# A change to a kernel

A Trainium2 kernel in raw Bass. Each change is traced through the code before it is run; then its result is given, and at the end why.

## The inputs

From the reference program:

~~~python
kernel_name = 'mk_lm_tower_d1_tok_ids768_r4_a3f2ce'
~~~

The reference program's inputs, by name, type and shape:

~~~text
x: int32 [8, 256]
L0_tok_emb: float32 [8000, 192]
L0_tok_Wq: float32 [64, 192]
L0_tok_bq: float32 [192]
L0_tok_Wk: float32 [64, 192]
L0_tok_bk: float32 [192]
L0_tok_Wv: float32 [64, 192]
L0_tok_bv: float32 [192]
L0_tok_Wf: float32 [192, 192]
L0_tok_bf: float32 [192]
L0_tok_g1: float32 [192]
L0_tok_b1: float32 [192]
L0_tok_g2: float32 [192]
L0_tok_b2: float32 [192]
L0_attn_Wq: float32 [192, 192]
L0_attn_Wk: float32 [192, 192]
L0_attn_Wv: float32 [192, 192]
L0_attn_Wo: float32 [192, 192]
L0_attn_proj: float32 [64, 16]
L0_ffn_ln1_g: float32 [192]
L0_ffn_ln1_b: float32 [192]
L0_ffn_qkv_w: float32 [192, 576]
L0_ffn_qkv_b: float32 [576]
L0_ffn_proj_w: float32 [192, 192]
L0_ffn_proj_b: float32 [192]
L0_ffn_ln2_g: float32 [192]
L0_ffn_ln2_b: float32 [192]
L0_ffn_gate_w: float32 [192, 8]
L0_ffn_w1: float32 [8, 192, 768]
L0_ffn_b1: float32 [8, 768]
L0_ffn_w2: float32 [8, 768, 192]
L0_ffn_b2: float32 [8, 192]
~~~

## The kernel

This version passes the check below. Parts that the changes do not touch are left out, as marked.

~~~python
from contextlib import ExitStack
import numpy as np
import concourse.bass as bass
from concourse import mybir
F32 = mybir.dt.float32
BF16 = mybir.dt.bfloat16
I32 = mybir.dt.int32
ALU = mybir.AluOpType
ACT = mybir.ActivationFunctionType
AX = mybir.AxisListType.X
B, S, D, V = 8, 256, 192, 8000
T = B * S
H, HD = 12, 16
G, J = 3, 4
DC = D // 3
C1 = D - 128
M = 64
E, HID = 8, 768
HT = HID // 128
NT = T // 128
# ... lines 21 to 26 stand in the diff
BN_EPS, LN_EPS, RF_EPS = 1e-5, 1e-5, 1e-4
class Chain:
    def __init__(self, eng, sem):
        self.eng, self.sem, self.base, self.k = eng, sem, 0, 0
    def put(self, ins):
        ins.then_inc(self.sem, 1)
        self.k += 1
    def wait(self):
        self.eng.wait_ge(self.sem, self.base + self.k)
    def link(self, ins):
        self.put(ins)
        self.wait()
# ... lines 39 to 46 left out
def build(nc, a, out):
    with ExitStack() as ctx:
        def sb(name, shape, dt=F32):
            return ctx.enter_context(nc.sbuf_tensor(name, shape, dt))
        def sem(name):
            return ctx.enter_context(nc.semaphore(name))
        PS = ctx.enter_context(nc.psum_tensor("PS", [128, 8, CH], F32))
        ident = sb("ident", [128, 128])
        half_ones = sb("half_ones", [128, 2, 2, HD])
        head_mask = sb("head_mask", [128, J])
# ... lines 57 to 62 stand in the diff
        tok_wk = sb("tok_wk", [128, G, J, 32])
        tok_wv = sb("tok_wv", [C1 + 1, D])
        tok_qb = sb("tok_qb", [128, G])
        tok_kb = sb("tok_kb", [128, G])
        tok_wf0 = sb("tok_wf0", [128, D])
        tok_wf1 = sb("tok_wf1", [C1 + 1, D])
# ... lines 69 to 91 left out
        gate0 = sb("gate0", [128, E])
        gate1 = sb("gate1", [C1, E])
        w1_0 = sb("w1_0", [128, E, HID])
        w1_1_all = sb("w1_1_all", [128, E, HID])
        w1_1 = w1_1_all[0:C1]
        w2_s = sb("w2_s", [128, E, HT, D])
        b1_s = sb("b1_s", [128, E, HT])
        b2_s = sb("b2_s", [E, D])
        tok_idx = sb("tok_idx", [128, NT], I32)
        idx_a = sb("idx_a", [128, NT], I32)
        idx_b = sb("idx_b", [128, NT], I32)
        rows = sb("rows", [128, NT, D])
        hT0 = sb("hT0", [128, T])
        hT1 = sb("hT1", [C1 + 1, T])
        nT0 = sb("nT0", [128, T])
        nT1 = sb("nT1", [C1 + 1, T])
        xT0 = sb("xT0", [128, T])
        xT1 = sb("xT1", [C1, T])
        oT0, oT1 = nT0, nT1
# ... lines 111 to 113 left out
        def carve(n, dt=F32):
            flat = w2_s[:].rearrange("p e t d -> p (e t d)")[:, carved[0]:carved[0] + n]
            carved[0] += n
            assert carved[0] <= E * HT * D
# ... lines 118 to 128 left out
        KP, QP = (early[:, n * FW:(n + 1) * FW].rearrange("p (t h m) -> p t h m", t=QT_, h=H) for n in range(2))
        QPT = early[:, 2 * FW:3 * FW].rearrange("p (t q n) -> p t q n", t=QT_, n=128)
        QK = early[:, 3 * FW:4 * FW].rearrange("p (g k q) -> p g k q", g=G, k=2)
        rsum = carve(S)
        on = carve(S)
        stats = sb("stats", [128, 2, NCH, 6])
# ... lines 135 to 143 stand in the diff
        fsub = sb("fsub", [128, 2, QT_, H])
        stab = sb("stab", [H, 1])
        stab_d = sb("stab_d", [H, H])
        CTX = carve(H * (HD + 1)).rearrange("p (q h d) -> p q h d", q=H // 2, h=2)
        oinv = sb("oinv", [128, QT_, H])
# ... lines 149 to 159 stand in the diff
            bn_var bn_root bn1_done ffn_ps lnm_ps ln_cent ln_sq lnv_ps ln_root ln_norm ln_aff
# ... lines 161 to 173 stand in the diff
            return w.rearrange("c (g j d) -> c g j d", g=G, j=J)
        heads = []
        for w, src, lo, n, r0 in ((tok_wq, a["L0_tok_Wq"], 0, DC, 0), (tok_wk, a["L0_tok_Wk"], 0, DC, DC),
                                  (rf_wq0, a["L0_attn_Wq"], 0, 128, 0), (rf_wq1, a["L0_attn_Wq"], 128, C1, 0),
                                  (rf_wk0, a["L0_attn_Wk"], 0, 128, 0), (rf_wk1, a["L0_attn_Wk"], 128, C1, 0)):
            for g in range(G):
# ... lines 180 to 192 left out
        def cols(t, k, v):
# ... lines 194 to 205 left out
        plain += cols(bn_g, 0, a["L0_tok_g1"]) + cols(bn_b, 0, a["L0_tok_b1"])
        plain += cols(bn_g, 1, a["L0_tok_g2"]) + cols(bn_b, 1, a["L0_tok_b2"])
        plain += cols(ln_g, 0, a["L0_ffn_ln1_g"]) + cols(ln_b, 0, a["L0_ffn_ln1_b"])
        plain += cols(ln_g, 1, a["L0_ffn_ln2_g"]) + cols(ln_b, 1, a["L0_ffn_ln2_b"])
        moe = [(w1_0[:], a["L0_ffn_w1"][:, 0:128, :].rearrange("e c n -> c e n")),
               (b1_s[:], a["L0_ffn_b1"].rearrange("e (t p) -> p e t", p=128)),
               (b2_s[:], a["L0_ffn_b2"])]
        late = [(w1_1, a["L0_ffn_w1"][:, 128:D, :].rearrange("e c n -> c e n"))]
        late += [(w2_s[:, e], a["L0_ffn_w2"][e].rearrange("(t p) d -> p t d", p=128)) for e in range(E)]
# ... lines 215 to 218 left out
        def _(sp):
            for dst, src in consts:
                sp.dma_start(dst[:], src).then_inc(s["const_in"], 16)
            sp.dma_start(tok_kb[:], a["c_kones"]).then_inc(s["pad_done"], 16)
            sp.dma_start(ff_kb[:], a["c_kones"]).then_inc(s["pad_done"], 16)
            for dst, src in plain:
                sp.dma_start(dst, src).then_inc(s["weights_in"], 16)
            sp.wait_ge(s["pad_done"], 32)
            sp.wait_ge(s["pool_set"], MEMSETS)
            for dst, src in heads:
# ... lines 229 to 239 stand in the diff
            k = 0
            for t in zeroed:
                nc.gpsimd.memset(t[:], 0.0).then_inc(s["pool_set"], 1)
                k += 1
            for t, v in ((mean_w[:], 1.0 / D), (ones12[:], 1.0), (eps_t[:], BN_EPS), (VA, 0.0), (QM, 0.0), (VB, 1.0), (rmax, 0.0), (half_ones[:], 0.0),
                         (half_ones[:, 0, 0], 1.0), (half_ones[:, 1, 1], 1.0),
                         (hT1[C1:, :], 1.0), (nT1[C1:, :], 1.0), (CTX, 0.0),
# ... lines 247 to 252 left out
            for t in range(NT):
                pool.indirect_dma_start(rows[:, t, :], None, a["L0_tok_emb"],
                                        bass.IndirectOffsetOnAxis(ap=idx_a[:, t:t + 1], axis=0)).then_inc(rows_in[t // QT_], 16)
            def then(value, name):
                pool.wait_ge(s[name], value)
                pool.sem_inc(s["pool_turn"], 1)
            def copy_in(src0, src1, b, slot):
                cols = bass.ds(b * S, S)
                nc.gpsimd.tensor_copy(in0[:, slot, :], src0[:, cols]).then_inc(s["in_ready"], 1)
                nc.gpsimd.tensor_copy(in1[:, slot, :], src1[:, cols]).then_inc(s["in_ready"], 1)
            def attention(src0, src1, s0):
                def turn(c, i):
                    then(3 * s0 + 18 * i + (3 * c + 2), "qkv_ev")
                    nc.gpsimd.tensor_copy(QTb[:, c % 2, :], QT[:, c % 2, :]).then_inc(s["cast_done"], 1)
                    nc.gpsimd.tensor_tensor(KMb[:, c % 2], KT[:, c % 2, :][:, None, :].broadcast_to([128, J, S]),
                                            head_mask[:, :, None].broadcast_to([128, J, S]), ALU.mult)\
                      .then_inc(s["cast_done"], 1)
                    if c % G == 0 and c // G + 1 < B:
# ... lines 271 to 274 left out
                with pool.Fori(0, 3) as i:
# ... lines 276 to 279 left out
            with pool.Fori(0, LAYERS) as l:
                then(l + 1, "h_ready")
                attention(hT0, hT1, l * STEPS)
            pool.wait_ge(s["ln_norm"], 2 * NCH)
            with pool.Fori(0, B) as b:
                then(b * 2 + 1, "rf_done")
# ... lines 286 to 303 stand in the diff
                if b >= 4:
                    pe.wait_ge(s["emb_ev"], 2 * (b - 3))
                for t in range(QT_):
                    pe.transpose(PS[:, 2 * (b % 4), 128 * t:128 * t + 128], rows[:, QT_ * b + t, 0:128], ident[:])
                    last = pe.transpose(PS[0:C1, 2 * (b % 4) + 1, 128 * t:128 * t + 128], rows[:, QT_ * b + t, 128:D],
                                        ident[:])
                last.then_inc(s["emb_ps"], 1)
            def proj(c, step, wq, wk, batch2):
# ... lines 312 to 317 left out
                for w, lo in ((wq, 0), (wk, S)):
                    for n, (wt, ch) in enumerate(w):
# ... lines 320 to 322 left out
            def proj_v(c, step, wv):
# ... lines 324 to 329 left out
                for t in range(QT_):
                    for n, (wt, ch) in enumerate(wv):
# ... lines 332 to 367 left out
            def weigh(c, step):
# ... lines 369 to 372 left out
                for n in range(2 * QT_):
                    hh, t = n // QT_, n % QT_
                    for lo in (0, 64):
                        for pr in range(2):
                            j = 2 * pr + hh
                            w = half_ones[:, hh].rearrange("p h d -> p (h d)") if lo else VA[:, c % G, t, j, :]
                            last = pe.matmul(PS[lo + 32 * pr:lo + 32 * pr + 32, 7, 0:S], w,
                                             P[:, 2 * (c % 2) + j // 2, j % 2, t, :], start=n == 0, stop=n == 2 * QT_ - 1,
                                             skip_group_check=True)
# ... lines 382 to 412 left out
            def linear(w0, w1, x0, x1, done):
                for c in range(NCH):
                    cs = slice(CH * c, CH * c + CH)
# ... lines 416 to 419 left out
            def layer_norm(x0, x1, y0, y1, n, src_ready=None):
                if src_ready:
                    pe.wait_ge(s[src_ready[0]], src_ready[1])
                for c in range(NCH):
                    cs = slice(CH * c, CH * c + CH)
                    pe.matmul(PS[:, c, :], mean_w[:], x0[:, cs], start=True, stop=False)
                    pe.matmul(PS[:, c, :], mean_w[0:C1, :], x1[0:C1, cs], start=False, stop=True).then_inc(s["lnm_ps"], 1)
                for c in range(NCH):
                    pe.wait_ge(s["ln_sq"], 2 * (n * NCH + c + 1))
# ... lines 429 to 439 left out
            with pe.Fori(0, B) as b:
                pe.wait_ge(s["in_ready"], b * 2 + IN0 + 2)
                pe.wait_ge(s["rf_done"], b * 2 + 1)
                for t in range(QT_):
                    ts = slice(128 * t, 128 * t + 128)
# ... lines 445 to 456 left out
                for k in range(2):
                    for t in range(QT_):
                        for g in range(G):
                            at = (k * QT_ + t) * H + J * g
# ... lines 461 to 487 left out
                for t, bank0 in enumerate((1, 3)):
                    for p in range(H // 2):
                        last = pe.transpose(PS[:, bank0 + p // 4, 128 * (p % 4):128 * (p % 4) + 128],
                                            QP[:, t, 2 * p:2 * p + 2, :].rearrange("p h m -> p (h m)"), ident[:])
# ... lines 492 to 500 left out
                for t in range(QT_):
                    pe.transpose(PS[:, 6, 128 * t:128 * t + 128], ob[:, t, 0:128], ident[:])
                    last = pe.transpose(PS[0:C1, 6, S + 128 * t:S + 128 * t + 128], ob[:, t, 128:D], ident[:])
                last.then_inc(s["rf_oT"], 1)
                pe.wait_ge(s["rf_oTev"], b * 2 + 2)
                for k, (lo, n) in enumerate(((0, 128), (128, C1))):
# ... lines 507 to 509 left out
            pe.wait_ge(s["rf_done"], 2 * B + 1)
            layer_norm(hT0, hT1, xT0, xT1, 1)
            pe.wait_ge(s["ln_norm"], 2 * 2 * NCH)
            layer_norm(xT0, xT1, nT0, nT1, 2)
            pe.wait_ge(s["ln_aff"], 2 * NCH)
            attention(LAYERS * STEPS, B * LAYERS + B, [(ff_wq0, 0), (ff_wq1, 1)], [(ff_wk0, 0), (ff_wk1, 1)],
# ... lines 516 to 518 left out
            pe.wait_ge(s["x2_done"], 2 * NCH)
            layer_norm(xT0, xT1, nT0, nT1, 3)
            pe.wait_ge(s["moe_in"], 16 * (len(moe) + len(late)))
            pe.wait_ge(s["ln_aff"], 4 * NCH)
            for c in range(NCH):
                cs = slice(CH * c, CH * c + CH)
                pe.matmul(PS[0:E, c, :], gate0[:], nT0[:, cs], start=True, stop=False)
                pe.matmul(PS[0:E, c, :], gate1[:], nT1[0:C1, cs], start=False, stop=True).then_inc(s["lg_ps"], 1)
            pe.wait_ge(s["lg_ev"], NCH)
# ... lines 528 to 573 stand in the diff
                nc.scalar.copy(hT0[:, S * b:S * b + S], PS[:, 2 * (b % 4), 0:S]).then_inc(s["emb_ev"], 1)
                nc.scalar.copy(hT1[0:C1, S * b:S * b + S], PS[0:C1, 2 * (b % 4) + 1, 0:S]).then_inc(s["emb_ev"], 1)
            def exps(c, step, scale):
                for h in range(2):
                    act.wait_ge(s["st_ps"], 2 * step + (h + 1))
                    nc.scalar.activation(P[:, 2 * (c % 2) + h].rearrange("p j t q -> p (j t q)"),
                                         PS[:, 2 * h:2 * h + 2, :].rearrange("p b q -> p (b q)"), ACT.Exp,
                                         scale=scale).then_inc(s["p_ready"], 1)
            def qkv(c, step, func, qb, kb):
                g = c % G
                act.wait_ge(s["proj_ps"], step + 1)
                nc.scalar.activation(QT[:, c % 2, :], PS[:, 6, 0:S], func, bias=qb[:, g:g + 1]).then_inc(s["qkv_ev"], 1)
                nc.scalar.activation(KT[:, c % 2, :], PS[:, 6, S:2 * S], func, bias=kb[:, g:g + 1]).then_inc(s["qkv_ev"], 1)
                act.wait_ge(s["v_ps"], step + 1)
                v = VA[:, g].rearrange("p t (q h) d -> p (t q) (h d)", h=2)
                nc.scalar.activation(bass.AP(tensor=v.tensor, offset=v.offset, ap=[v.ap[0], v.ap[1], [48, 2], [1, HD]]),
                                     PS[:, 5, 0:128].rearrange("p (t h d) -> p t h d", h=2, d=HD), func)\
                  .then_inc(s["qkv_ev"], 1)
            def attention(s0, func, qb, kb, scale):
                def turn(c, i):
                    step = s0 + 6 * i + c
                    exps(c, step, scale)
# ... lines 596 to 601 left out
                with act.Fori(0, 3) as i:
# ... lines 603 to 606 left out
            def layer_norm(y0, y1, n, aff=None):
                for c in range(NCH):
                    cs = slice(CH * c, CH * c + CH)
                    act.wait_ge(s["ln_cent"], 2 * (n * NCH + c + 1))
                    if c >= 2:
                        act.wait_ge(s["lnv_ps"], n * NCH + c - 1)
                    nc.scalar.activation(sq[:, c % 2, 0, :], y0[:, cs], ACT.Square).then_inc(s["ln_sq"], 1)
                    nc.scalar.activation(sq[0:C1, c % 2, 1, :], y1[0:C1, cs], ACT.Square).then_inc(s["ln_sq"], 1)
                for c in range(NCH):
                    act.wait_ge(s["lnv_ps"], n * NCH + c + 1)
                    if c >= 2:
                        act.wait_ge(s["ln_norm"], 2 * (n * NCH + c - 1))
                    nc.scalar.activation(rstd[:, c % 2, :], PS[:, 4 + c, :], ACT.Sqrt, bias=eps_t[:, 0:1])\
                      .then_inc(s["ln_root"], 1)
                if aff is not None:
                    for c in range(NCH):
                        cs = slice(CH * c, CH * c + CH)
                        act.wait_ge(s["ln_norm"], 2 * (n * NCH + c + 1))
                        nc.scalar.activation(y0[:, cs], y0[:, cs], ACT.Identity, bias=ln_b[:, aff, 0:1],
                                             scale=ln_g[:, aff, 0:1]).then_inc(s["ln_aff"], 1)
                        nc.scalar.activation(y1[0:C1, cs], y1[0:C1, cs], ACT.Identity, bias=ln_b[0:C1, aff, 1:2],
                                             scale=ln_g[0:C1, aff, 1:2]).then_inc(s["ln_aff"], 1)
            act.wait_ge(s["weights_in"], WEIGHTS_IN)
            with act.Fori(0, LAYERS) as l:
                attention(l * STEPS, ACT.Relu, tok_qb, tok_kb, float(D) ** -0.5)
                for n in range(2):
                    act.wait_ge(s["bn_var"], l * 4 + 2 * (n + 1))
                    nc.scalar.activation(bn_s[:, 2, :], mv[:, :, 1], ACT.Sqrt, bias=eps_t[:, 0:1])\
                      .then_inc(s["bn_root"], 1)
            layer_norm(nT0, nT1, 0)
            with act.Fori(0, B) as b:
                act.wait_ge(s["rf_v"], b + 1)
                nc.scalar.copy(VB[:, :, :, 0:HD], PS[:, 7, 0:QT_ * D].rearrange("p (t h d) -> p t h d", t=QT_, h=H))\
                  .then_inc(s["rf_vev"], 1)
                for g, bank in enumerate((6, 3, 4)):
                    act.wait_ge(s["rf_qk"], b * 3 + (g + 1))
                    for dst, func in ((QK, ACT.Copy), (SQ, ACT.Square)):
                        nc.scalar.activation(dst[:, g].rearrange("p k q -> p (k q)"), PS[:, bank, :], func,
                                             scale=float(HD) ** -0.25).then_inc(s["rf_qkev"], 1)
                for k, X in enumerate((KP, QP)):
# ... lines 647 to 650 left out
                for k in range(2):
                    nc.scalar.copy(CTX[64 * k:64 * k + 64, :, k, :],
                                   PS[64 * k:64 * k + 64, 0, 0:204].rearrange("p (q h d) -> p q h d", h=2, d=HD + 1)[:, :, k, :])\
                      .then_inc(s["rf_ctxev"], 1)
                for t, bank0 in enumerate((1, 3)):
                    act.wait_ge(s["rf_qpT"], b * 2 + (t + 1))
                    nc.scalar.copy(QPT[:, t].rearrange("p q n -> p (q n)"),
# ... lines 658 to 660 left out
                nc.scalar.copy(obT0[:], PS[:, 6, 0:S]).then_inc(s["rf_oTev"], 1)
                nc.scalar.copy(obT1[:], PS[0:C1, 6, S:2 * S]).then_inc(s["rf_oTev"], 1)
            layer_norm(xT0, xT1, 1)
            layer_norm(nT0, nT1, 2, 0)
            attention(LAYERS * STEPS, ACT.Identity, ff_qb, ff_kb, float(HD) ** -0.5)
            layer_norm(nT0, nT1, 3, 1)
# ... lines 667 to 693 stand in the diff
            ch.link(ts_(idx_b[:], tok_idx[:], 0, V, ALU.is_lt, ALU.mult))
            ch.link(tt(idx_b[:], idx_b[:], tok_idx[:], ALU.add))
            ts_(idx_a[:], idx_b[:], 0, V - 1, ALU.max, ALU.min).then_inc(s["idx_ready"], 1)
            for b in range(B):
                dve.wait_ge(rows_in[b], 32)
                r = rows[:, QT_ * b:QT_ * b + QT_, :]
                if b > 0:
                    dve.wait_ge(s["emb_sum"], b)
                ch.link(tt(ob[:], r, pos[:], ALU.add))
                tt(r, r, ob[:], ALU.add).then_inc(s["emb_sum"], 1)
            dve.wait_ge(s["emb_ev"], 2 * B)
            dve.sem_inc(s["h_ready"], 1)
            def maxima(c, step):
                for j in range(J):
                    dve.wait_ge(s["smax_ps"], 4 * step + (j + 1))
                    nc.vector.tensor_reduce(rmax[:, :, j, HD], PS[:, 4 + j % 2, :].rearrange("p (t k) -> p t k", t=QT_),
                                            AX, ALU.max).then_inc(s["smax_red"], 1)
                dve.wait_ge(s["mT_ps"], step + 1)
                for j in range(J):
                    r = slice(32 * j, 32 * j + 32)
                    tt(QM[r, c % 2, j, :], QT[r, c % 2, :], PS[r, 4, 0:S], ALU.subtract).then_inc(s["aug_done"], 1)
            def normalise(c, step, b, add):
                g = c % G
                lo, cols = 64 * (g % 2), bass.ds(b * S, S)
                rs = slice(lo, lo + 64)
                dve.wait_ge(s["av_ps"], step + 1)
                ch.link(nc.vector.reciprocal(rsum[0:64, :], PS[64:128, 7, 0:S]))
                if add:
                    dst = (hT0, hT1)[g // 2][rs, cols]
                    ch.link(tt(on[rs, :], PS[0:64, 7, 0:S], rsum[0:64, :], ALU.mult))
                    tt(dst, dst, on[rs, :], ALU.add).then_inc(s["o_done"], 1)
                else:
                    tt((oT0, oT1)[g // 2][rs, cols], PS[0:64, 7, 0:S], rsum[0:64, :], ALU.mult).then_inc(s["o_done"], 1)
            def attention(s0, add):
                def turn(c, i):
# ... lines 729 to 731 left out
                    if c > 0:
                        normalise(c - 1, step - 1, 2 * i + (c - 1) // G, add)
# ... lines 734 to 745 left out
            def batch_norm(n, done, roots):
                for c in range(NCH):
                    cs = slice(CH * c, CH * c + CH)
# ... lines 749 to 754 left out
                scale, shift, part = bn_s[:, 0, :], bn_s[:, 1, :], bn_s[:, 2, :]
# ... lines 756 to 763 left out
            def add_linear(x0, x1, ps, at):
                for c in range(NCH):
                    cs = slice(CH * c, CH * c + CH)
                    dve.wait_ge(s[ps], at + (2 * c + 2))
                    for k, (x, n) in enumerate(((x0, 128), (x1, C1))):
                        yield tt(x[0:n, cs], x[0:n, cs], PS[0:n, 2 * c + k, :], ALU.add)
            def layer_norm(x0, x1, y0, y1, n):
                for c in range(NCH):
                    cs = slice(CH * c, CH * c + CH)
                    dve.wait_ge(s["lnm_ps"], n * NCH + c + 1)
                    tt(y0[:, cs], x0[:, cs], PS[:, c, :], ALU.subtract).then_inc(s["ln_cent"], 1)
                    tt(y1[0:C1, cs], x1[0:C1, cs], PS[0:C1, c, :], ALU.subtract).then_inc(s["ln_cent"], 1)
                for c in range(NCH):
                    cs = slice(CH * c, CH * c + CH)
                    dve.wait_ge(s["ln_root"], n * NCH + c + 1)
                    ch.link(nc.vector.reciprocal(rstd[:, c % 2, :], rstd[:, c % 2, :]))
                    tt(y0[:, cs], y0[:, cs], rstd[:, c % 2, :], ALU.mult).then_inc(s["ln_norm"], 1)
                    tt(y1[0:C1, cs], y1[0:C1, cs], rstd[0:C1, c % 2, :], ALU.mult).then_inc(s["ln_norm"], 1)
# ... lines 782 to 795 left out
            with dve.Fori(0, B) as b:
# ... lines 797 to 805 left out
                nc.vector.tensor_reduce(flat[1], dd[1], AX, ALU.max).then_inc(s["rf_fmax"], 1)
                dve.wait_ge(s["rf_stT"], b + 1)
                ch.link(nc.vector.tensor_reduce(stab[:], PS[0:H, 7, 0:S], AX, ALU.max))
                ts_(stab_d[:], ident[0:H, 0:H], stab[:, 0:1], None, ALU.mult).then_inc(s["rf_std"], 1)
# ... lines 810 to 814 left out
                for k, X in ((1, KP), (0, QP)):
                    tt(X.rearrange("p t h m -> p (t h) m"), dd[k], wide(sub[k]), ALU.subtract).then_inc(s["rf_sub"], 1)
                for n, X in enumerate((KP, QP)):
                    dve.wait_ge(s["rf_exp"], b * 2 + (n + 1))
                    v = X.rearrange("p t h m -> p (t h m)")
                    ts_(v, v, RF_EPS, None, ALU.add).then_inc(s["rf_eps"], 1)
# ... lines 821 to 823 left out
                ch.link(nc.vector.reciprocal(oi, o[:, :, HD]))
                ch.link(tt(ob[:].rearrange("p t (h d) -> p (t h) d", d=HD), o[:, :, 0:HD],
                           oi[:, :, None].broadcast_to([128, QT_ * H, HD]), ALU.mult))
                dve.sem_inc(s["rf_o"], 1)
                dve.wait_ge(s["rf_y"], b + 1)
                for k, (x, n) in enumerate(((hT0, 128), (hT1, C1))):
                    dst = x[0:n, bass.ds(b * S, S)]
                    tt(dst, dst, PS[0:n, 7, S * k:S * k + S], ALU.add).then_inc(s["rf_done"], 1)
                ch.leave(mark, B)
            dve.wait_ge(s["rf_done"], 2 * B + 1)
            layer_norm(hT0, hT1, xT0, xT1, 1)
            dve.wait_ge(s["ln_norm"], 2 * 2 * NCH)
            layer_norm(xT0, xT1, nT0, nT1, 2)
            attention(LAYERS * STEPS, False)
            for ins in add_linear(xT0, xT1, "xp_ps", 0):
                ins.then_inc(s["x2_done"], 1)
            dve.wait_ge(s["x2_done"], 2 * NCH)
            layer_norm(xT0, xT1, nT0, nT1, 3)
            tt(hT0[:], hT0[:], xT0[:], ALU.add).then_inc(s["res_done"], 1)
            tt(hT1[0:C1, :], hT1[0:C1, :], xT1[:], ALU.add).then_inc(s["res_done"], 1)
            def by_token(v):
                return v[:, :, None].broadcast_to([128, NT, E])
            numbers = expert_no[:, None, :].broadcast_to([128, NT, E])
            dve.wait_ge(s["lgT_ps"], 1)
            ch.link(nc.vector.tensor_copy(lg[:].rearrange("p t e -> p (t e)"), PS[:, 4, 0:NT * E]))
            logits = lg[:]
            for n in range(2):
                top, first, pick = gs[:, n, :], gs[:, 3, :], gt[:, 3 + n]
                ch.link(nc.vector.tensor_reduce(top, logits, AX, ALU.max))
                ch.link(tt(gt[:, 0], logits, by_token(top), ALU.is_equal))
                ch.link(stt(gt[:, 1], gt[:, 0], -float(2 * E), numbers, ALU.mult, ALU.add))
                ch.link(nc.vector.tensor_reduce(first, gt[:, 1], AX, ALU.min))
                ch.link(tt(pick, gt[:, 1], by_token(first), ALU.is_equal))
# ... lines 857 to 863 stand in the diff
            ch.link(tt(gs[:, 5, :], gs[:, 2, :], gs[:, 4, :], ALU.mult))
# ... lines 865 to 882 stand in the diff
    ho = np.zeros((128, J), np.float32)
    kones = np.zeros((128, G), np.float32)
    for j in range(J):
        ho[32 * j:32 * j + HD, j] = 0.5
        kones[32 * j + HD, :] = 1
    c["c_head_ones"], c["c_kones"] = ho, kones
    p, i = np.meshgrid(np.arange(S), np.arange(D // 2))
    pe = np.zeros((S, D), dtype=np.float32)
# ... lines 891 to 896 stand in the diff
    import concourse.bacc as bacc
    from concourse.bass_utils import run_bass_kernel_spmd
    nc = bacc.Bacc("TRN2", target_bir_lowering=False, num_devices=1)
    arrays, aps = {}, {}
    given = {n: np.ascontiguousarray(v) for n, v in inputs.items()}
    given["c_projT"] = np.ascontiguousarray(given["L0_attn_proj"].T)
    given.update(constants())
    for name, v in given.items():
# ... lines 905 to 907 left out
        aps[name] = nc.dram_tensor(f"in_{name}", v.shape, mybir.dt.from_np(v.dtype), kind="ExternalInput").ap()
    out = nc.dram_tensor("out_0", (B, S, D), F32, kind="ExternalOutput").ap()
# ... lines 910 to 912 left out
~~~

## The check

Each version is built for the chip and then run in the instruction-level simulator with its race detector on. The run must end, and the outputs must be finite and agree with the reference within bounds. A version can fail by a data race, a semaphore race, a deadlock, NaN or inf, wrong values, a read of memory that it has not written, or a refusal by the build. The simulator fills memory that was never written with NaN and refuses most reads of bytes that still belong to an earlier tile. The race detector takes semaphore waits and drains, with what follows from them, as order. Queue order serves between TensorE's matmuls and transposes, except in the row-tile case below; on another engine it does not order a compute instruction's write after an earlier compute instruction's read, whatever the distance. It also counts as data races, when nothing orders them, two engines on one PSUM bank and 32-partition quadrant, reads included; two matmuls from different row tiles of one tiling mode into one bank and quadrant; and two Pool instructions in which different Q7 cores both read or both write the same 16 partitions, the cores being counted from each operand's start partition. A wait on an engine's compute instruction covers its earlier compute instructions. Most reads of SBUF or PSUM bytes last written under another tensor's name are refused, padding included.

## Change 1, to the kernel above

~~~diff
--- before.py
+++ after.py
@@ -21,6 +21,11 @@
 QT_ = S // 128
 CH = 512
 NCH = T // CH
+TK = 2
+TILES = TK * NT + E - 1
+UN = 6
+TURNS = (TILES - TILES % UN) // UN
+ROW = D + 2
 LAYERS = 2
 LAYER_LINKS = 84
 STEPS = B * G
@@ -57,6 +62,10 @@
         head_ones = sb("head_ones", [128, J])
         pos = sb("pos", [128, QT_, D])
         expert_no = sb("expert_no", [128, E])
+        upper = sb("upper", [128, 128])
+        ones = sb("ones", [128, 128])
+        token_no = sb("token_no", [128, NT], I32)
+        marks = sb("marks", [128, NT + TILES])
         mean_w = sb("mean_w", [128, 128])
         ones12 = sb("ones12", [H, 128])
         tok_wq = sb("tok_wq", [128, G, J, 32])
@@ -135,9 +144,9 @@
         mv = sb("mv", [128, 2, 2])
         eps_t = sb("eps_t", [128, 1])
         bn_s = sb("bn_s", [128, 3, 2])
-        HB = sb("HB", [128, 2, HT, CH])
-        sq = HB[:, 1, 0:4].rearrange("p (k c) q -> p k c q", k=2)
-        rstd = HB[:, 1, 4:6]
+        HB = sb("HB", [128, 2 * HT * CH])
+        sq = HB[:, 6 * CH:10 * CH].rearrange("p (k c q) -> p k c q", k=2, q=CH)
+        rstd = HB[:, 10 * CH:12 * CH].rearrange("p (k q) -> p k q", q=CH)
         SQ = carve(G * 2 * S).rearrange("p (g k q) -> p g k q", g=G, k=2)
         VB = carve(QT_ * H * (HD + 1)).rearrange("p (t h d) -> p t h d", t=QT_, h=H)
         fmax = sb("fmax", [128, 2, QT_, H])
@@ -149,11 +158,32 @@
         ob = carve(QT_ * D).rearrange("p (t d) -> p t d", t=QT_)
         obT0 = carve(S)
         obT1 = carve(S)[0:C1]
-        lgT, gatesT = (HB[0:E, 0].rearrange("p m q -> p (m q)")[:, 0:T], HB[0:E, 1].rearrange("p m q -> p (m q)")[:, 0:T])
+        lgT, gatesT = HB[0:E, 0:T], xT1[0:E, :]
         lg = sb("lg", [128, NT, E])
         gt = sb("gt", [128, 6, NT, E])
         gs = sb("gs", [128, 6, NT])
-        gT_b = sb("gT_b", [E, S])
+        def area(t, at, *dims):
+            n = int(np.prod(dims))
+            names = " ".join(f"d{k}" for k in range(len(dims)))
+            return t[:, at:at + n].rearrange(f"p ({names}) -> p {names}", **{f"d{k}": v for k, v in enumerate(dims)})
+        XR = area(HB, 0, NT, ROW)
+        RUN = NT * ROW
+        run = [area(HB, RUN + k * (8 + NT) * E, 8 + NT, E) for k in range(2)]
+        more = area(HB, RUN + 2 * (8 + NT) * E, E, NT)
+        told = HB[0:1, RUN + 1024:RUN + 1024 + TILES * E].rearrange("p (n e) -> p n e", e=E)
+        erun = sb("erun", [128, 2, 8 + E + 1])
+        count = sb("count", [128, E])
+        slot = sb("slot", [128, TK, NT], I32)
+        tile_f = sb("tile_f", [1, TILES])
+        tile_e = sb("tile_e", [1, TILES], I32)
+        W1S = [area(xT0, 0, 2, HID), area(HB, RUN, 2, HID)]
+        XT = area(xT0, 2 * HID, 2, 2, 128)
+        XL = area(HB, RUN + 2 * HID, UN, ROW)
+        HD_ = area(nT0, 0, 2, HT, 128)
+        YS = area(nT0, 2 * HID, 2, D)
+        B1S = sb("B1S", [128, 2, HT])
+        slots_d = nc.dram_tensor("slots_d", (TILES * 128, ROW), F32).ap()
+        sums_d = nc.dram_tensor("sums_d", (T + 128, D), F32).ap()
         names = """const_in weights_in moe_in pad_done out_done
             idx_ready pool_set pool_turn dve_step emb_sum emb_ps emb_ev h_ready
             in_ready proj_ps v_ps qkv_ev cast_done smax_ps smax_red mT_ps aug_done st_ps p_ready av_ps o_done
@@ -161,13 +191,16 @@
             rf_v rf_vev rf_qk rf_qkev rf_diag rf_diagev rf_dd rf_fmax rf_stT rf_std rf_stb rf_sub rf_exp rf_eps rf_ctx rf_ctxev
             rf_qpT rf_qpTev rf_out rf_o rf_oT rf_oTev rf_y rf_done
             xp_ps x2_done res_done lg_ps lg_ev lgT_ps gate_arg gate_exp gates_done gT_ps gT_ev
-            fin_in fin_ps fin_cp fin_ev up_ps hid_ready down_ps y_done""".split()
+            picks_done count_ps slots_done meta_done xr_ps xr_ev scatter_a scatter_b fill_done tile_e_done
+            sum_ps sum_ev sums_in w1_in xt_ps xt_ev l1_ps hid_ready y_ps y_scaled y_added""".split()
         s = {n: sem(n) for n in names}
         rows_in = [sem(f"rows_in{b}") for b in range(B)]
+        tile_in = [sem(f"tile_in{c}") for c in range(UN)]
         ctx.enter_context(nc.allow_non_contiguous_dma(reason="small vectors laid onto partitions once"))
         block = ctx.enter_context(nc.Block())
         consts = [(ident, a["c_ident"]), (head_mask, a["c_head_mask"]), (head_ones, a["c_head_ones"]),
                   (pos, a["c_pos"].rearrange("(t p) d -> p t d", p=128)), (expert_no, a["c_expert_no"]),
+                  (upper, a["c_upper"]), (ones, a["c_ones"]), (token_no, a["c_token_no"]), (marks, a["c_marks"]),
                   (tok_idx, a["x"].rearrange("b (t p) -> p (b t)", p=128))]
         pads = []
         def by_head(w):
@@ -229,11 +262,30 @@
                 sp.dma_start(dst, src).then_inc(s["weights_in"], 16)
             for dst, src in moe:
                 sp.dma_start(dst, src).then_inc(s["moe_in"], 16)
+            sp.dma_start(slots_d.rearrange("(n p) c -> p n c", p=128),
+                         a["c_empty"][:, None, :].broadcast_to([128, TILES, ROW])).then_inc(s["fill_done"], 16)
+            sp.dma_start(sums_d[T:], a["c_empty"][:, 0:D]).then_inc(s["fill_done"], 16)
             sp.wait_ge(s["o_done"], (LAYERS + 1) * STEPS)
             for dst, src in late:
                 sp.dma_start(dst, src).then_inc(s["moe_in"], 16)
-            sp.wait_ge(s["y_done"], 4 + NCH * 4 * E)
-            sp.dma_start(out.rearrange("b (t p) d -> p (b t) d", p=128), rows[:]).then_inc(s["out_done"], 16)
+            sp.wait_ge(s["sum_ev"], NT)
+            sp.dma_start(sums_d[0:T].rearrange("(t p) d -> p t d", p=128), rows[:]).then_inc(s["sums_in"], 16)
+            sp.wait_ge(s["fill_done"], 32)
+            sp.wait_ge(s["scatter_a"], 16 * NT)
+            sp.wait_ge(s["scatter_b"], 16 * NT)
+            def load(n, c):
+                sp.dma_start(XL[:, c, :], slots_d[bass.ds(n * 128, 128), :]).then_inc(tile_in[c], 16)
+            for c in range(UN):
+                load(c, c)
+            with sp.Fori(0, TURNS - 1) as i:
+                for c in range(UN):
+                    sp.wait_ge(s["y_added"], i * (16 * UN) + (16 * (c + 1) + 32))
+                    load(i * UN + (c + UN), c)
+            for n in range(UN * TURNS, TILES):
+                sp.wait_ge(s["y_added"], 16 * (n - UN + 1) + 32)
+                load(n, n % UN)
+            sp.wait_ge(s["y_added"], 16 * TILES + 32)
+            sp.dma_start(out.rearrange("b s d -> (b s) d"), sums_d[0:T]).then_inc(s["out_done"], 16)
             sp.wait_ge(s["out_done"], 16)
         @block.gpsimd
         def _(pool):
@@ -286,18 +338,29 @@
                 copy_in(nT0, nT1, b, 0)
             pool.wait_ge(s["ln_aff"], 2 * NCH)
             attention(nT0, nT1, LAYERS * STEPS)
-            pool.wait_ge(s["res_done"], 2)
-            pool.wait_ge(s["gT_ev"], 1)
-            with pool.Fori(0, B) as b:
-                then(b + 1, "fin_ps")
-                cols = bass.ds(b * S, S)
-                nc.gpsimd.tensor_copy(in0[:, 0, :], hT0[:, cols]).then_inc(s["fin_in"], 1)
-                nc.gpsimd.tensor_copy(in1[0:C1, 0, :], hT1[0:C1, cols]).then_inc(s["fin_in"], 1)
-                nc.gpsimd.tensor_copy(gT_b[:], gatesT[:, cols]).then_inc(s["fin_in"], 1)
+            pool.wait_ge(s["fill_done"], 32)
+            pool.wait_ge(s["slots_done"], 1)
+            for k in range(TK):
+                pool.wait_ge(s["meta_done"], k + 1)
+                for t in range(NT):
+                    if k == 0:
+                        pool.wait_ge(s["xr_ev"], t + 1)
+                    pool.indirect_dma_start(slots_d, bass.IndirectOffsetOnAxis(ap=slot[:, k, t:t + 1], axis=0),
+                                            XR[:, t, :], None).then_inc(s["scatter_b" if k else "scatter_a"], 16)
+            pool.wait_ge(s["sums_in"], 16)
+            def add_tile(n, c):
+                then(n + 3, "y_scaled")
+                then(n * 16 + 32, "y_added")
+                pool.indirect_dma_start(sums_d, bass.IndirectOffsetOnAxis(ap=XL[:, c, D:D + 1].bitcast(I32), axis=0),
+                                        YS[:, c % 2, :], None, compute_op=ALU.add).then_inc(s["y_added"], 16)
+            with pool.Fori(0, TURNS) as i:
+                for c in range(UN):
+                    add_tile(i * UN + c, c)
+            for n in range(UN * TURNS, TILES):
+                add_tile(n, n % UN)
         @block.tensor
         def _(pe):
-            pe.sem_inc(s["fin_ps"], 1)
-            pe.sem_inc(s["down_ps"], 8)
+            pe.sem_inc(s["y_ps"], 2)
             pe.wait_ge(s["const_in"], 16 * len(consts))
             for b in range(B):
                 pe.wait_ge(s["emb_sum"], b + 1)
@@ -528,46 +591,82 @@
             for t in range(NT):
                 last = pe.transpose(PS[:, 4, E * t:E * t + E], lgT[:, 128 * t:128 * t + 128], ident[0:E, 0:E])
             last.then_inc(s["lgT_ps"], 1)
+            def turn_x(t):
+                if t >= 2:
+                    pe.wait_ge(s["xr_ev"], t - 1)
+                pe.transpose(PS[:, 5 + t % 2, 0:128], nT0[:, 128 * t:128 * t + 128], ident[:])
+                pe.transpose(PS[:, 5 + t % 2, 128:D], nT1[0:C1, 128 * t:128 * t + 128], ident[0:C1, 0:C1])\
+                  .then_inc(s["xr_ps"], 1)
+            for t in range(NT // 2):
+                turn_x(t)
+            pe.wait_ge(s["picks_done"], 1)
+            picks = gt[:, 2].rearrange("p t e -> p (t e)")
+            pe.matmul(PS[:, 7, 0:NT * E], upper[:], picks, start=True, stop=True)
+            pe.matmul(PS[:, 7, NT * E:2 * NT * E], ones[:], picks, start=True, stop=True).then_inc(s["count_ps"], 1)
+            for t in range(NT // 2, NT):
+                turn_x(t)
             pe.wait_ge(s["gates_done"], 1)
             for t in range(NT):
                 last = pe.transpose(PS[0:E, t // 4, 128 * (t % 4):128 * (t % 4) + 128], gt[:, 5, t, :], ident[:])
             last.then_inc(s["gT_ps"], 1)
             pe.wait_ge(s["gT_ev"], 1)
-            with pe.Fori(0, B) as b:
-                pe.wait_ge(s["fin_in"], b * 3 + 3)
-                pe.wait_ge(s["fin_ev"], b + 1)
-                for t in range(QT_):
-                    ts = slice(128 * t, 128 * t + 128)
-                    pe.matmul(PS[:, 5 + t, 0:D], gT_b[:, ts], b2_s[:], start=True, stop=True)
-                    pe.transpose(PS[:, 5 + t, D:D + 128], in0[:, 0, ts], ident[:])
-                    last = pe.transpose(PS[:, 5 + t, D + 128:2 * D], in1[0:C1, 0, ts], ident[0:C1, 0:C1])
-                last.then_inc(s["fin_ps"], 1)
-            def up(c, cs, e):
+            pe.wait_ge(s["xr_ev"], NT)
+            pe.wait_ge(s["res_done"], 2)
+            for t in range(NT):
+                ts = slice(128 * t, 128 * t + 128)
+                if t >= 2:
+                    pe.wait_ge(s["sum_ev"], t - 1)
+                o = PS[:, 5 + t % 2, 0:D]
+                pe.matmul(o, gatesT[:, ts], b2_s[:], start=True, stop=False, skip_group_check=True)
+                pe.matmul(o[:, 0:128], hT0[:, ts], ident[:], start=False, stop=False, skip_group_check=True)
+                pe.matmul(o[:, 128:D], hT1[0:C1, ts], ident[0:C1, 0:C1], start=False, stop=True, skip_group_check=True)\
+                  .then_inc(s["sum_ps"], 1)
+            def turn_tile(n, c, i):
+                pe.wait_ge(tile_in[c % UN], i * 16 + 16 * (c // UN + 1))
+                pe.wait_ge(s["xt_ev"], n * 2 + 2)
+                x = XL[:, c % UN, :]
+                pe.transpose(PS[:, 4 + c % 2, 0:128], x[:, 0:128], ident[:])
+                pe.transpose(PS[0:C1, 4 + c % 2, 128:256], x[:, 128:D], ident[:]).then_inc(s["xt_ps"], 1)
+            def up(n, c):
+                pe.wait_ge(s["w1_in"], n * 3 + 3)
+                pe.wait_ge(s["xt_ev"], n * 2 + 6)
+                pe.wait_ge(s["hid_ready"], n * HT + HT)
                 for m in range(HT):
-                    k = HT * e + m
-                    pe.wait_ge(s["hid_ready"], c * (E * HT) + (k + 1))
-                    pe.matmul(PS[:, k % 4, :], w1_0[:, e, 128 * m:128 * m + 128], nT0[:, cs], start=True, stop=False)
-                    pe.matmul(PS[:, k % 4, :], w1_1[:, e, 128 * m:128 * m + 128], nT1[0:C1, cs], start=False, stop=True)\
-                      .then_inc(s["up_ps"], 1)
-            def down(c, e):
-                pe.wait_ge(s["hid_ready"], c * (E * HT) + (HT * (e + 1) + 4))
-                for q in range(4):
-                    pe.wait_ge(s["y_done"], c * (4 * E) + (4 * e + q + 1))
-                    for m in range(HT):
-                        last = pe.matmul(PS[:, 4 + q, 0:D], HB[:, e % 2, m, 128 * q:128 * q + 128], w2_s[:, e, m, :],
-                                         start=m == 0, stop=m == HT - 1)
-                    last.then_inc(s["down_ps"], 1)
-            pe.wait_ge(s["fin_ev"], B + 1)
-            with pe.Fori(0, NCH) as c:
-                cs = bass.ds(c * CH, CH)
-                up(c, cs, 0)
-                for e in range(E):
-                    if e + 1 < E:
-                        up(c, cs, e + 1)
-                    down(c, e)
+                    o = PS[:, 2 * (c % 2) + m // 3, 128 * (m % 3):128 * (m % 3) + 128]
+                    w = W1S[c % 2]
+                    pe.matmul(o, w[:, 0, 128 * m:128 * m + 128], XT[:, c % 2, 0], start=True, stop=False)
+                    last = pe.matmul(o, w[0:C1, 1, 128 * m:128 * m + 128], XT[0:C1, c % 2, 1], start=False, stop=True)
+                    if m % 3 == 2:
+                        last.then_inc(s["l1_ps"], 1)
+            def down(n, c):
+                e = pe.value_load(tile_e[0:1, bass.ds(n, 1)], min_val=0, max_val=E - 1)
+                pe.wait_ge(s["hid_ready"], n * HT + 3 * HT)
+                pe.wait_ge(s["y_scaled"], n + 1)
+                for m in range(HT):
+                    last = pe.matmul(PS[:, 6 + c % 2, 0:D], HD_[:, c % 2, m], w2_s[:, bass.ds(e, 1), m, :],
+                                     start=m == 0, stop=m == HT - 1)
+                last.then_inc(s["y_ps"], 1)
+            pe.wait_ge(s["tile_e_done"], 1)
+            pe.wait_ge(s["sum_ev"], NT)
+            turn_tile(0, 0, 0)
+            up(0, 0)
+            turn_tile(1, 1, 0)
+            def step(n, c, i):
+                if not (isinstance(n, int) and n + 1 >= TILES):
+                    up(n + 1, c + 1)
+                if not (isinstance(n, int) and n + 2 >= TILES):
+                    turn_tile(n + 2, c + 2, i)
+                down(n, c)
+            with pe.Fori(0, TURNS) as i:
+                for c in range(UN):
+                    step(i * UN + c, c, i)
+            for n in range(UN * TURNS, TILES):
+                step(n, n % UN, TURNS)
         @block.scalar
         def _(act):
-            act.sem_inc(s["hid_ready"], 4)
+            act.sem_inc(s["hid_ready"], 2 * HT)
+            act.sem_inc(s["xt_ev"], 4)
+            act.sem_inc(s["y_scaled"], 2)
             act.wait_ge(s["pool_set"], MEMSETS)
             for b in range(B):
                 act.wait_ge(s["emb_ps"], b + 1)
@@ -667,27 +766,58 @@
             for c in range(NCH):
                 act.wait_ge(s["lg_ps"], c + 1)
                 nc.scalar.copy(lgT[:, CH * c:CH * c + CH], PS[0:E, c, :]).then_inc(s["lg_ev"], 1)
+            def turned_x(t):
+                act.wait_ge(s["xr_ps"], t + 1)
+                nc.scalar.copy(XR[:, t, 0:D], PS[:, 5 + t % 2, 0:D]).then_inc(s["xr_ev"], 1)
+            act.wait_ge(s["lgT_ps"], 1)
+            for t in range(2):
+                turned_x(t)
             act.wait_ge(s["gate_arg"], 1)
             nc.scalar.activation(gs[:, 2, :], gs[:, 2, :], ACT.Exp).then_inc(s["gate_exp"], 1)
+            for t in range(2, NT):
+                turned_x(t)
+            act.wait_ge(s["res_done"], 2)
             act.wait_ge(s["gT_ps"], 1)
             nc.scalar.copy(gatesT, PS[0:E, 0:4, :].rearrange("p b q -> p (b q)")).then_inc(s["gT_ev"], 1)
-            with act.Fori(0, B) as b:
-                act.wait_ge(s["fin_ps"], b + 2)
-                nc.scalar.copy(rows[:, bass.ds(b * QT_, QT_), :], PS[:, 5:7, D:2 * D]).then_inc(s["fin_cp"], 1)
-            with act.Fori(0, NCH) as c:
-                for e in range(E):
-                    for m in range(HT):
-                        k = HT * e + m
-                        act.wait_ge(s["up_ps"], c * (E * HT) + (k + 1))
-                        if m == 0:
-                            act.wait_ge(s["down_ps"], c * (4 * E) + 4 * (e + 1))
-                        nc.scalar.activation(HB[:, e % 2, m, :], PS[:, k % 4, :], ACT.Gelu, bias=b1_s[:, e, m:m + 1])\
-                          .then_inc(s["hid_ready"], 1)
+            for t in range(NT):
+                act.wait_ge(s["sum_ps"], t + 1)
+                nc.scalar.copy(rows[:, t, :], PS[:, 5 + t % 2, 0:D]).then_inc(s["sum_ev"], 1)
+            def turned(n, c):
+                act.wait_ge(s["xt_ps"], n + 1)
+                nc.scalar.copy(XT[:, c % 2, 0], PS[:, 4 + c % 2, 0:128]).then_inc(s["xt_ev"], 1)
+                nc.scalar.copy(XT[0:C1, c % 2, 1], PS[0:C1, 4 + c % 2, 128:256]).then_inc(s["xt_ev"], 1)
+            def hidden(n, c):
+                for m in range(HT):
+                    if m % 3 == 0:
+                        act.wait_ge(s["l1_ps"], n * 2 + (m // 3 + 1))
+                    if m == 0:
+                        act.wait_ge(s["y_ps"], n + 1)
+                    nc.scalar.activation(HD_[:, c % 2, m], PS[:, 2 * (c % 2) + m // 3, 128 * (m % 3):128 * (m % 3) + 128],
+                                         ACT.Gelu, bias=B1S[:, c % 2, m:m + 1]).then_inc(s["hid_ready"], 1)
+            def scaled(n, c):
+                act.wait_ge(s["y_ps"], n + 3)
+                act.wait_ge(s["y_added"], n * 16 + 16)
+                nc.scalar.activation(YS[:, c % 2], PS[:, 6 + c % 2, 0:D], ACT.Copy, scale=XL[:, c % UN, D + 1:D + 2])\
+                  .then_inc(s["y_scaled"], 1)
+            act.wait_ge(s["xr_ps"], NT)
+            turned(0, 0)
+            hidden(0, 0)
+            turned(1, 1)
+            def step(n, c):
+                if not (isinstance(n, int) and n + 1 >= TILES):
+                    hidden(n + 1, c + 1)
+                if not (isinstance(n, int) and n + 2 >= TILES):
+                    turned(n + 2, c + 2)
+                scaled(n, c)
+            with act.Fori(0, TURNS) as i:
+                for c in range(UN):
+                    step(i * UN + c, c)
+            for n in range(UN * TURNS, TILES):
+                step(n, n % UN)
         @block.vector
         def _(dve):
             dve.sem_inc(s["rf_done"], 1)
-            dve.sem_inc(s["fin_ev"], 1)
-            dve.sem_inc(s["y_done"], 4)
+            dve.sem_inc(s["y_added"], 32)
             ch = Chain(dve, s["dve_step"])
             tt, ts_, stt = nc.vector.tensor_tensor, nc.vector.tensor_scalar, nc.vector.scalar_tensor_tensor
             dve.wait_ge(s["const_in"], 16 * len(consts))
@@ -857,7 +987,11 @@
                 if n == 0:
                     ch.link(stt(gt[:, 2], pick, -3e38, lg[:], ALU.mult, ALU.add))
                     logits = gt[:, 2]
+            tt(gt[:, 2], gt[:, 3], gt[:, 4], ALU.add).then_inc(s["picks_done"], 1)
             tt(gs[:, 2, :], gs[:, 1, :], gs[:, 0, :], ALU.subtract).then_inc(s["gate_arg"], 1)
+            for r in run:
+                ch.put(nc.vector.memset(r, 0.0))
+            ch.put(nc.vector.memset(erun[:], 0.0))
             dve.wait_ge(s["gate_exp"], 1)
             ch.link(ts_(gs[:, 4, :], gs[:, 2, :], 1.0, None, ALU.add))
             ch.link(nc.vector.reciprocal(gs[:, 4, :], gs[:, 4, :]))
@@ -865,18 +999,52 @@
             ch.link(tt(gt[:, 0], gt[:, 3], by_token(gs[:, 4, :]), ALU.mult))
             ch.link(tt(gt[:, 1], gt[:, 4], by_token(gs[:, 5, :]), ALU.mult))
             tt(gt[:, 5], gt[:, 0], gt[:, 1], ALU.add).then_inc(s["gates_done"], 1)
-            with dve.Fori(0, B) as b:
-                dve.wait_ge(s["fin_cp"], b + 1)
-                r = rows[:, bass.ds(b * QT_, QT_), :]
-                tt(r, r, PS[:, 5:7, 0:D], ALU.add).then_inc(s["fin_ev"], 1)
-            dve.wait_ge(s["fin_ev"], B + 1)
-            with dve.Fori(0, NCH) as c:
-                for e in range(E):
-                    for q in range(4):
-                        dve.wait_ge(s["down_ps"], c * (4 * E) + (4 * e + q + 9))
-                        r = rows[:, bass.ds(c * 4 + q, 1), :]
-                        stt(r, PS[:, 4 + q, 0:D], gt[:, 5, bass.ds(c * 4 + q, 1), e], r, ALU.mult, ALU.add)\
-                            .then_inc(s["y_done"], 1)
+            dve.wait_ge(s["gates_done"], 1)
+            dve.wait_ge(s["count_ps"], 1)
+            inside, total = (PS[:, 7, k * NT * E:(k + 1) * NT * E].rearrange("p (t e) -> p t e", e=E) for k in range(2))
+            ch.link(nc.vector.tensor_copy(run[0][:, 9:8 + NT, :], total[:, 0:NT - 1, :]))
+            for k in range(4):
+                x, y = run[k % 2], run[(k + 1) % 2]
+                ch.link(tt(y[:, 8:8 + NT, :], x[:, 8:8 + NT, :], x[:, 8 - 2 ** k:8 + NT - 2 ** k, :], ALU.add))
+            before = run[0][:, 8:8 + NT, :]
+            ch.link(tt(count[:], before[:, NT - 1, :], total[:, NT - 1, :], ALU.add))
+            ch.link(tt(more, count[:, :, None].broadcast_to([128, E, NT]),
+                       marks[:, None, 0:NT].broadcast_to([128, E, NT]), ALU.is_gt))
+            ch.link(nc.vector.tensor_reduce(erun[:, 0, 9:9 + E], more, AX, ALU.add))
+            for k in range(3):
+                x, y = erun[:, k % 2, :], erun[:, (k + 1) % 2, :]
+                ch.link(tt(y[:, 8:9 + E], x[:, 8:9 + E], x[:, 8 - 2 ** k:9 + E - 2 ** k], ALU.add))
+            first, end = erun[:, 1, 8:8 + E], erun[:, 1, 9:9 + E]
+            ch.link(stt(gt[:, 2], first[:, None, :].broadcast_to([128, NT, E]), 128.0, before, ALU.mult, ALU.add))
+            ch.link(tt(gt[:, 2], gt[:, 2], inside, ALU.add))
+            ch.link(tt(gt[:, 0:2], gt[:, 3:5], gt[:, 2:3].broadcast_to([128, TK, NT, E]), ALU.mult))
+            ch.link(nc.vector.tensor_reduce(gs[:, 0:2, :], gt[:, 0:2], AX, ALU.add))
+            nc.vector.tensor_copy(slot[:], gs[:, 0:2, :]).then_inc(s["slots_done"], 1)
+            dve.wait_ge(s["lgT_ps"], 1)
+            ch.link(nc.vector.tensor_copy(XR[:, :, D].bitcast(I32), token_no[:]))
+            nc.vector.tensor_copy(XR[:, :, D + 1], gs[:, 4, :]).then_inc(s["meta_done"], 1)
+            ch.link(tt(told, end[0:1, None, :].broadcast_to([1, TILES, E]),
+                       marks[0:1, NT:, None].broadcast_to([1, TILES, E]), ALU.is_le))
+            ch.link(nc.vector.tensor_reduce(tile_f[:], told, AX, ALU.add))
+            ts_(tile_e[:], tile_f[:], float(E - 1), None, ALU.min).then_inc(s["tile_e_done"], 1)
+            def stage(n, c):
+                e = dve.value_load(tile_e[0:1, bass.ds(n, 1)], min_val=0, max_val=E - 1)
+                if not isinstance(n, int) or n >= 2:
+                    dve.wait_ge(s["l1_ps"], n * 2 - 2)
+                w = W1S[c % 2]
+                nc.vector.tensor_copy(w[:, 0], w1_0[:, bass.ds(e, 1), :].rearrange("p a n -> p (a n)")).then_inc(s["w1_in"], 1)
+                nc.vector.tensor_copy(w[0:C1, 1], w1_1[:, bass.ds(e, 1), :].rearrange("p a n -> p (a n)")).then_inc(s["w1_in"], 1)
+                nc.vector.tensor_copy(B1S[:, c % 2], b1_s[:, bass.ds(e, 1), :].rearrange("p a n -> p (a n)")).then_inc(s["w1_in"], 1)
+            dve.wait_ge(s["moe_in"], 16 * (len(moe) + len(late)))
+            dve.wait_ge(s["tile_e_done"], 1)
+            stage(0, 0)
+            stage(1, 1)
+            dve.wait_ge(s["scatter_a"], 16 * NT)
+            nc.vector.tensor_copy(XR[:, :, D + 1], gs[:, 5, :]).then_inc(s["meta_done"], 1)
+            with dve.Fori(0, TURNS) as i:
+                for c in range(UN):
+                    stage(i * UN + (c + 2), c)
+            stage(TILES - 1, UN * TURNS)
 def constants():
     c = {"c_ident": np.eye(128, dtype=np.float32)}
     c["c_head_mask"] = np.repeat(np.eye(J, dtype=np.float32), 32, axis=0)
@@ -891,6 +1059,14 @@
     pe[:, ::2] = np.sin(p / 2500 ** (2 * i / D)).T
     pe[:, 1::2] = np.cos(p / 2500 ** (2 * i / D)).T
     c["c_pos"] = pe
+    c["c_upper"] = np.triu(np.ones((128, 128), np.float32), 1)
+    c["c_ones"] = np.ones((128, 128), np.float32)
+    c["c_token_no"] = np.arange(T, dtype=np.int32).reshape(NT, 128).T.copy()
+    marks = np.concatenate([128 * np.arange(NT), np.arange(TILES)]).astype(np.float32)
+    c["c_marks"] = np.tile(marks, (128, 1))
+    empty = np.zeros((128, ROW), np.int32)
+    empty[:, D] = T + np.arange(128)
+    c["c_empty"] = empty.view(np.float32)
     c["c_expert_no"] = np.tile(np.arange(E, dtype=np.float32), (128, 1))
     return c
 def kernel(**inputs):
~~~

### Trace

1. The diff, hunk by hunk.
- Constants: NT=16, so TILES=39, UN=6, TURNS=6, ROW=194; the tail is n=36..38.
- Buffers: `HB` becomes flat (6144 words); new `upper`, `ones`, `token_no`, `marks`, `erun`, `count`, `slot`, `tile_f`, `tile_e`, `B1S`; views `XR`, `run`, `more`, `told`, `XL`, `W1S`, `XT`, `HD_`, `YS`; DRAM `slots_d`, `sums_d`. `gT_b` goes, `gatesT` moves to `xT1`.
- Semaphores: the `fin_*`, `up_ps`, `down_ps`, `y_done` set is replaced; `tile_in` has six.
- SP: fills, store of `rows`, tile loads, final copy. Pool: scatters and accumulating scatters.
- PE: `turn_x`, counts on bank 7, sums on banks 5/6, tiles on banks 0-3, 4/5, 6/7.
- ACT: evacuations, Gelu, scaling. DVE: slot arithmetic, then `stage`, which copies one expert's w1 and b1.
- Host constants.

2. Do the `HB` views collide? XR is 0..3104, `run` 3104..3488, `more` 3488..3616, `told` 4128..4440, W1S[1] 3104..4640, XL 4640..5804, all inside 6144. `lgT` is 0..2048 on partitions 0-7; ACT and DVE both wait `lgT_ps` 1 before writing XR. The `run` memsets land on `sq`, whose PE reads precede `lgT_ps`. W1S[1] overwrites `run`, `more` and `told` after linked reads and the wait on `tile_e_done`.

3. Other reused storage. W1S[0] is xT0 0..1536, XT 1536..2048; DVE's own residual read of xT0 precedes many waited chain links, and ACT waits `res_done` 2. HD_ is nT0 0..1536 and YS 1536..1920; ACT waits `xr_ps` NT, after all PE reads of nT0. `gatesT` in xT1 is written after `res_done` 2. Space grows by roughly 0.9 KiB net, and no total can be formed.

4. Is the slot arithmetic right? `run[0][9:24]` takes totals 0..14, so index 8 stays 0; four shifts 1, 2, 4, 8 give the exclusive prefix and end in run[0]. `more` counts marks 128j below the count, the ceiling of count/128, at most 16. Three steps over `erun` end in row 1, with `first` at 8..15 and `end` at 9..16. `upper` is strictly triangular, so `inside` is exclusive. DVE rewrites gt[:,2] only after `count_ps` 1, so PE has read `picks`. The values stay below 2^24, exact in fp32. At most 39 tiles occur, and an unused one is clamped to expert 7. This part holds.

5. Does the front part deadlock? PE needs `xr_ev` 6 for t=7. ACT turns t=0,1 and waits `gate_arg`, which DVE raises without needing PE after `lgT_ps`; then ACT goes on. `gates_done` needs `gate_exp`, issued before ACT's t=2. `gT_ev` follows `xr_ps` 16 and `res_done`. DVE's wait for `scatter_a` 256 needs `meta_done` 1 and `slots_done`, both earlier. No cycle is found.

6. Sums on banks 5/6: PE waits `xr_ev` NT, then `sum_ev` t-1. The three matmuls form one group with `start=True` only on the first, which covers all 192 columns. Bank reuse is ordered.

7. Loads of XL. Tile 6 waits 16+32=48, which is tile 0 added (32+16). For i=4, c=5 (n=35) the value is 384+96+32=512=32+16·30, tile 29 added. The last, n=38, waits 16·33+32=560, tile 32 added. `tile_in` for tile 6 (i=0, c+2=6) waits 16·2=32, its second load. Correct.

8. PE to ACT, per tile. `xt_ev` starts at 4: `turn_tile` n waits 2n+2, copy n-2 done; `up` n waits 2n+6, copy n done. `hid_ready` starts at 12: `up` n waits 6n+6, hidden n-2 done, freeing banks 2(c%2) and the next; `down` n waits 6n+18, hidden n done. `l1_ps` rises by 2 per tile. `y_ps` starts at 2: hidden n waits n+1, down n-2 done, freeing HD_. `scaled` n waits n+3 and y_added 16n+16, add n-2 done, freeing YS. Parity survives because UN is even. The initial bank 4 read by DVE is covered by `tile_e_done`.

9. Accumulation: Pool waits y_added 16n+32, the preceding add complete, so accumulates never overlap. The Trainium skill's DMA page requires unique indices within one scatter; tokens of one expert are distinct and empty rows carry T+p. `sums_d[T:]` is filled first.

10. What frees the buffers that `stage` writes? It waits `l1_ps` at n*2-2. For n=2 that is 2, reached when the last matmul of `up(0)` finishes. That orders W1S[0], whose only reader is PE. The same stage then runs `nc.vector.tensor_copy(B1S[:, c % 2], b1_s...)`. Who reads B1S[:,0]? `hidden(0,0)` on ACT, through `bias=B1S[:, c % 2, m:m + 1]` for m=0..5.

11. Could something else hold DVE back until those reads end? ACT's m=3,4,5 themselves wait `l1_ps` 2, the very value DVE waits for, so both start from one event. In `stage(2)` DVE has no wait on `hid_ready`, `y_ps` or `y_scaled`. Its earlier wait, `scatter_a` 256, follows Pool's `xr_ev` waits, all raised before ACT's `hidden(0,0)`. PE's order does not help: before `up(0)` completes it waited `hid_ready` only at 6, already met by the initial 12. So the B1S write at n=2 is unordered with ACT's reads for m=3..5, and indeed m=0..2.

12. Middle trip, n=20: DVE waits `l1_ps` 38, matmuls of tile 18. PE before that point waited `hid_ready` 6·18+6=114, which is hidden 16, and for down 16 likewise 114. Hidden 18 (reaching 126) is uncovered. The last, n=38, waits 74 and has the same hole for hidden 36. The two w1 copies in front delay the B1S write but give no order. The reverse direction is sound: `up` waits `w1_in` 3n+3, and ACT follows through `l1_ps`.

13. Remaining places, briefly. The scatters of one phase go to distinct rows of `slots_d`; whether the detector resolves indirect rows is not shown. The rewrite of XR's gate column waits `scatter_a` 256, so that is ordered. `w2_s[:, bass.ds(e, 1), m, :]` has a size-1 middle dimension with 192 columns, nothing visibly illegal.

14. Weighing: the arithmetic and the other handshakes close, and no hang appears. The one fault is the B1S double buffer, freed on PE's completion although ACT is its reader. It lacks order on every schedule, so the race detector should report DVE's write of B1S[:,0] in `stage(2)` against ACT's Gelu bias reads of tile 0. The forecast is a data race.

Verdict before the run: it fails with a data race (chance of passing: 5 in 100).

### Result

The version failed with a data race.

~~~text
RaceCondition: Single-core race (core 0)
WRITE(B1S) without proper synchronization with prior op READ(B1S) which is Activation instruction #605, but this WRITE is only synchronized with Activation instructions through #604.
Prior Instruction I-4649 : ACT Activation wait:S[y_ps]>=1 out=[dt.float32@nT0_set:[[2048, 128], [1, 128]]] in=[dt.float32@PS_set:[[4096, 128], [1, 128]], dt.float32@B1S_set:[[12, 128], [1, 1]], 1, 0] func=ActivationFunctionType.Gelu  update:S[hid_ready]++1
Current Instruction I-6244 : DVE TensorCopy out=[dt.float32@B1S_set:[[12, 128], [1, 6]]] in=[dt.float32@b1_s_set:R[DVE_tmp_6249][[48, 128], [1, 6]]]  update:S[w1_in]++1
~~~

## Trying a fix

Steps 10 to 12 found it: `I-6244` is the copy into `B1S` in `stage(2)`, and `I-4649`, ACT #605 waiting `y_ps` 1, is tile 0's first Gelu. DVE is ordered only through #604. The repair must make the bias copy wait for `hidden(n - 2)`, or 6n+6 on `hid_ready`.

~~~diff
--- before.py
+++ after.py
@@ -1035,4 +1035,5 @@
                 nc.vector.tensor_copy(w[:, 0], w1_0[:, bass.ds(e, 1), :].rearrange("p a n -> p (a n)")).then_inc(s["w1_in"], 1)
                 nc.vector.tensor_copy(w[0:C1, 1], w1_1[:, bass.ds(e, 1), :].rearrange("p a n -> p (a n)")).then_inc(s["w1_in"], 1)
+                dve.wait_ge(s["hid_ready"], n * HT + HT)
                 nc.vector.tensor_copy(B1S[:, c % 2], b1_s[:, bass.ds(e, 1), :].rearrange("p a n -> p (a n)")).then_inc(s["w1_in"], 1)
             dve.wait_ge(s["moe_in"], 16 * (len(moe) + len(late)))
~~~

`hid_ready` starts at 12 and gains 6 per tile, so 6n+6 means all six Gelus of tile n-2 are finished. Stages 0 and 1 wait 6 and 12, met at once; stage 38 waits 234, the end of `hidden(36)`. That tile needs only weights staged earlier, so no cycle arises. No storage is added. The remaining risk is a fault hidden behind this one, such as the indirect DMAs or the dynamic weight slice; the other tile handshakes close when recounted. Chance of passing: 83 in 100.

The patched version stopped with an error in the simulator.

~~~text
RuntimeError: Attempt to update semaphore #192 y_added in software dma but it must start at 0 and instead its value is 32
~~~

### A second try, on top of the first

The `B1S` race is no longer reported; the run now stops at another fault, which the first one hid. Pool's accumulating scatter in `add_tile` is a software DMA that increments `y_added`, and the message requires that semaphore to start at 0. The change's line `dve.sem_inc(s["y_added"], 32)` has already raised it to 32. The Trainium skill's DMA page likewise asks for a dedicated semaphore that is 0 at its first DMA use. The repair must drop that credit and take 32 off every wait. SP and Pool then wait the plain counts. ACT's wait would become 16n-16, negative at n=0; 16n is its safe form and also covers add n-2. The other printed pre-raised semaphores, `xt_ev`, `hid_ready`, `y_scaled` and `y_ps`, carry no DMA.

~~~diff
--- before.py
+++ after.py
@@ -280,10 +280,10 @@
             with sp.Fori(0, TURNS - 1) as i:
                 for c in range(UN):
-                    sp.wait_ge(s["y_added"], i * (16 * UN) + (16 * (c + 1) + 32))
+                    sp.wait_ge(s["y_added"], i * (16 * UN) + 16 * (c + 1))
                     load(i * UN + (c + UN), c)
             for n in range(UN * TURNS, TILES):
-                sp.wait_ge(s["y_added"], 16 * (n - UN + 1) + 32)
+                sp.wait_ge(s["y_added"], 16 * (n - UN + 1))
                 load(n, n % UN)
-            sp.wait_ge(s["y_added"], 16 * TILES + 32)
+            sp.wait_ge(s["y_added"], 16 * TILES)
             sp.dma_start(out.rearrange("b s d -> (b s) d"), sums_d[0:T]).then_inc(s["out_done"], 16)
             sp.wait_ge(s["out_done"], 16)
@@ -351,5 +351,5 @@
             def add_tile(n, c):
                 then(n + 3, "y_scaled")
-                then(n * 16 + 32, "y_added")
+                then(n * 16, "y_added")
                 pool.indirect_dma_start(sums_d, bass.IndirectOffsetOnAxis(ap=XL[:, c, D:D + 1].bitcast(I32), axis=0),
                                         YS[:, c % 2, :], None, compute_op=ALU.add).then_inc(s["y_added"], 16)
@@ -797,5 +797,5 @@
             def scaled(n, c):
                 act.wait_ge(s["y_ps"], n + 3)
-                act.wait_ge(s["y_added"], n * 16 + 16)
+                act.wait_ge(s["y_added"], n * 16)
                 nc.scalar.activation(YS[:, c % 2], PS[:, 6 + c % 2, 0:D], ACT.Copy, scale=XL[:, c % UN, D + 1:D + 2])\
                   .then_inc(s["y_scaled"], 1)
@@ -818,5 +818,4 @@
         def _(dve):
             dve.sem_inc(s["rf_done"], 1)
-            dve.sem_inc(s["y_added"], 32)
             ch = Chain(dve, s["dve_step"])
             tt, ts_, stt = nc.vector.tensor_tensor, nc.vector.tensor_scalar, nc.vector.scalar_tensor_tensor
~~~

`y_added` is 0 at the first scatter and rises by 16 per tile. SP's reloads wait 16 for tile 0 and 528 for tile 32, and the final copy waits 624, all 39 adds. ACT's 16n asks for add n-1, which needs only `scaled(n - 1)`, so no cycle forms, though scaling no longer runs beside the preceding add. Nothing else changes in count or space. The remaining risk is a later fault in the tile loop or the accumulated sums. Chance of passing: 77 in 100.

The patched version passed the check.

Each run bears out its own cause: after the first hunk `B1S` is not reported, and after the `y_added` hunks the check passes (not run on a chip). Both faults are cured, the second with more order than needed. ACT's `n * 16` waits for add n-1 where add n-2 frees `YS`, so that overlap is lost; a count raised by Pool could keep it. The second cause's list of pre-raised semaphores misses `dve.sem_inc(s["rf_done"], 1)`; it carries no DMA either. The first try's claim that the other tile handshakes close holds for their counts only, since the simulator refuses `y_added` with its initial 32.

## Why change 1 failed

A buffer is free when its own reader has finished. That follows from the code; the Trainium skill's architecture page adds that the engines run independently unless a semaphore stands between them. Before the change ACT read `b1_s` in place, so no bias was overwritten.

The second rule comes from the second run: a semaphore that a software DMA increments must start at 0. The old `y_done` could be pre-raised because DVE's compute incremented it.

On a chip, tile 0 could take tile 2's bias whenever the two `W1S` copies finish before the Gelus. That is real harm though timing dependent (not run).

The trace in hindsight. The forecast of a data race was right, by the true cause. Steps 10 to 12 decided it, and their numbers stand.

Step 14 is wrong in calling it "the one fault" and in saying that the other handshakes close. Steps 7 and 9 counted the initial 32 of `y_added` correctly but did not ask whether a semaphore that a software DMA increments may be raised beforehand; the second run shows that the simulator refuses it.

The result does not settle step 13's doubt over indirect rows. The patched version's pass shows only that the detector reported nothing there, not whether it resolves the rows.

To carry over. When one wait is meant to free several double buffers refilled together, list each buffer's reader by engine and check that the wait covers that engine's last read. Here the weights were read by PE and the bias by ACT. When a semaphore is given an initial credit, check also that no software DMA increments it.
